# A change to a kernel

A Trainium2 kernel in raw Bass. Each change is traced through the code before it is run; then its result is given, and at the end why.

## The inputs

From the reference program:

~~~python
kernel_name = 'mk_conv_seq_d4_conv_nchw16_8d143f'
~~~

The reference program's inputs, by name, type and shape:

~~~text
x: float32 [8, 16, 512, 512]
L0_conv_w1: float32 [16, 16, 3, 3]
L0_conv_b1: float32 [16]
L0_conv_w2: float32 [16, 16, 3, 3]
L0_conv_b2: float32 [16]
L1_conv_w1: float32 [16, 16, 3, 3]
L1_conv_b1: float32 [16]
L1_conv_w2: float32 [16, 16, 3, 3]
L1_conv_b2: float32 [16]
L3_conv_w1: float32 [16, 16, 3, 3]
L3_conv_b1: float32 [16]
L3_conv_w2: float32 [16, 16, 3, 3]
L3_conv_b2: float32 [16]
~~~

## The kernel

This version passes the check below. Parts that the changes do not touch are left out, as marked.

~~~python
import numpy as np
import concourse.bass as bass
from concourse import mybir
from contextlib import ExitStack
F32 = mybir.dt.float32
F32R = mybir.dt.float32r
I32 = mybir.dt.int32
ALU = mybir.AluOpType
ACT = mybir.ActivationFunctionType
AX = mybir.AxisListType
C, H, W = 16, 512, 512
ROWS = 6
TILES = -(-(H + 1) // ROWS)
PAIR = 2 * C
LEAD = 2
BLK = 8
LOSS_TH = 10.0
FLAT_TH = 1e-6
MAGIC = 1.5 * 2.0**23
# ... lines 20 to 31 left out
def build_phase_a(nc, x, bands_d, bias_d, mask_d, x2, consts, gmax):
    images = x.shape[0]
# ... lines 34 to 36 left out
    XR, YR = 4, 8
    with ExitStack() as ctx:
        def sb(name, shape, dt=F32):
            return ctx.enter_context(nc.sbuf_tensor(name, shape, dt))
        def sem(name):
            return ctx.enter_context(nc.semaphore(name))
# ... lines 43 to 56 left out
        ps = [ctx.enter_context(nc.psum_tensor(f"ps{k}", [128, 2, W], F32)) for k in range(4)]
        params_in = sem("params_in")
        zeroed = sem("zeroed")
# ... lines 60 to 72 left out
        d_ready = sem("d_ready")
        tile_max_ready = sem("tile_max_ready")
        acc_done = sem("acc_done")
        max_ready = sem("max_ready")
        block = ctx.enter_context(nc.Block())
        N_ZERO = 13
        def steps(eng, step):
            for s in range(UA):
                step(s, s, lambda d, r, s=s: (s + d) // r)
            with eng.Fori(0, n_steps // UA - 1) as i:
                for j in range(UA, 2 * UA):
                    step(UA * i + j, j, lambda d, r, j=j: UA // r * i + (j + d) // r)
        @block.sync
        def _(sp):
            sp.dma_start(w_raw[:, :, :, :], bands_d).then_inc(params_in, 16)
            sp.dma_start(bias_t[:, :], bias_d).then_inc(params_in, 16)
            sp.dma_start(mask[:, :, :], mask_d[:, 0:4, 0:n_steps]).then_inc(params_in, 16)
            sp.wait_ge(zeroed, N_ZERO)
            sp.dma_start(x2[0:LEAD * C, :], zeros[0:LEAD * C, :]).then_inc(lead_stored, 16)
            def rows(b, h, k):
                return x[b, :, bass.ds(h, k), :].rearrange("c h w -> h c w")
            def load(n, slot, b, t, edge=None):
                sp.wait_ge(y_main, n + 1)
                top, low = xw[64:128, slot, :], xw[0:64, slot, :]
                if edge == "first":
                    sp.dma_start(top, zeros[64:128, 0:W]).then_inc(x_in[slot], 16)
                else:
                    sp.dma_start(top, rows(b, ROWS * t - 4, 4)).then_inc(x_in[slot], 16)
                if edge == "last":
                    sp.dma_start(xw[32:64, slot, :], zeros[32:64, 0:W]).then_inc(edge_zeroed, 16)
                    sp.wait_ge(edge_zeroed, 16 * (b + 1))
                    sp.dma_start(xw[0:32, slot, :], rows(b, ROWS * t, 2)).then_inc(x_in[slot], 16)
                else:
                    sp.dma_start(low, rows(b, ROWS * t, 4)).then_inc(x_in[slot], 16)
            with sp.Fori(0, images // 2) as u:
                for v in range(2):
                    b, first = 2 * u + v, TILES * v
                    n0 = 2 * TILES * u + first
                    load(n0, first % XR, b, 0, "first")
                    with sp.Fori(0, (TILES - 2) // XR) as i:
                        for j in range(1, XR + 1):
                            load(n0 + (XR * i + j), (first + j) % XR, b, XR * i + j)
                    last = TILES - 1
                    load(n0 + last, (first + last) % XR, b, last, "last")
            for n in range(n_tiles, n_steps + 1):
                load(n, n % XR, 0, 1)
            sp.wait_ge(lead_stored, 16)
        @block.gpsimd
        def _(pool):
            pool.memset(zeros[:, :], 0.0).then_inc(zeroed, 1)
            pool.memset(acc[:, :], 0.0).then_inc(zeroed, 1)
            pool.memset(ow[:, :, :], 0.0).then_inc(zeroed, 1)
            pool.memset(yw[:, :, :], 0.0).then_inc(zeroed, 1)
            pool.memset(hw[1][:, :, :], 0.0).then_inc(zeroed, 1)
            def step(s, at, _):
                if at >= 7:
# ... lines 129 to 135 stand in the diff
            steps(pool, step)
            pool.wait_ge(max_ready, 1)
            pool.partition_all_reduce(gmax[:, 1:2], gmax[:, 0:1], 128, bass.bass_isa.ReduceOp.max) \
                .then_inc(max_ready, 1)
            pool.wait_ge(max_ready, 2)
        @block.tensor
        def _(pe):
            pe.wait_ge(w_split, 2)
            def step(s, at, _):
                for k in range(4):
                    if at < 2 * k:
                        continue
                    n, r = s - 2 * k, (at - 2 * k) % 2
                    pe.wait_ge(lo_ready[k], n + 1)
                    if at - 2 * k >= 2:
                        if k in (0, 2):
                            pe.wait_ge(h_filled[k + 1], 2 * n - 3)
                        else:
                            pe.wait_ge(t_ready[k], n - 1)
                    out = ps[k][:, r, :]
                    for kw in range(3):
                        h, l = hi[k][:, r, kw:kw + W], lo[k][:, r, kw:kw + W]
                        pe.matmul(out, hi_w[:, k, kw, :], h, start=kw == 0, stop=False)
                        pe.matmul(out, hi_w[:, k, kw, :], l, start=False, stop=False)
                        last = pe.matmul(out, lo_w[:, k, kw, :], h, start=False, stop=kw == 2)
                    last.then_inc(conv_done[k], 1)
            steps(pe, step)
        @block.scalar
        def _(act):
            act.wait_ge(params_in, 48)
            nc.scalar.activation(hi_w[:, :, :, :], w_raw[:, :, :, :], ACT.Copy).then_inc(w_split, 1)
            def split_x(n, r, slot, rounds):
                act.wait_ge(x_in[slot], 32 * (rounds + 1))
                nc.scalar.activation(hi[0][:, r, 1:W + 1], xw[:, slot, :], ACT.Copy) \
                    .then_inc(hi_ready[0], 1)
            def relu_rows(k, n, at, s_pair):
                r = at % 2
                m, b = mask[:, k - 1, bass.ds(n, 1)], mbias[:, k - 1, bass.ds(n, 1)]
# ... lines 174 to 178 left out
                nc.scalar.activation(hw[k][:, r, :], ps[k - 1][:, r, :], ACT.Relu, scale=m, bias=b) \
                    .then_inc(h_filled[k], 1)
                if at >= 1:
                    nc.scalar.activation(hw[k][96:128, 1 - r, :], ps[k - 1][0:32, r, :], ACT.Relu,
                                         scale=m[0:32, :], bias=b[0:32, :]).then_inc(h_filled[k], 1)
            def affine_rows(k, n, at):
# ... lines 185 to 191 left out
                nc.scalar.activation(tw[k][:, r, :], ps[k][:, r, :], ACT.Identity,
                                     scale=mask[:, k, bass.ds(n, 1)],
                                     bias=mbias[:, k, bass.ds(n, 1)]).then_inc(t_ready[k], 1)
            act.wait_ge(zeroed, N_ZERO)
            split_x(0, 0, 0, 0)
            def step(s, at, quot):
# ... lines 198 to 203 left out
                if at >= 3:
                    n, r = s - 3, (at - 3) % YR
                    act.wait_ge(y_main, n + 2 + XR)
                    nc.scalar.activation(yw[64:96, r, :], yw[96:128, (r + 1) % YR, :], ACT.Copy) \
# ... lines 208 to 212 left out
                if at >= 7:
                    n = s - 7
                    act.wait_ge(o_ready, n + 1)
                    act.dma_start(x2[bass.ds((ROWS * n + LEAD) * C, ROWS * C), :],
                                  ow[0:96, (at - 7) % 2, :]).then_inc(o_stored[(at - 7) % 2], 16)
            act.wait_ge(w_split, 4)
            steps(act, step)
# ... lines 220 to 222 left out
        @block.vector
        def _(dve):
            for k in range(4):
                nc.vector.memset(hi[k][:, :, :].bitcast(F32), 0.0).then_inc(zeroed, 1)
                nc.vector.memset(lo[k][:, :, :].bitcast(F32), 0.0).then_inc(zeroed, 1)
            dve.wait_ge(params_in, 48)
            dve.wait_ge(w_split, 1)
            nc.vector.tensor_tensor(lo_w[:, :, :, :], w_raw[:, :, :, :],
                                    hi_w[:, :, :, :].bitcast(F32), ALU.subtract).then_inc(w_split, 1)
            for k in range(4):
                last = nc.vector.tensor_scalar(mbias[:, k, :], mask[:, k, :], bias_t[:, k:k + 1], None,
                                               ALU.mult)
                if k % 2:
                    last.then_inc(w_split, 1)
            dve.wait_ge(zeroed, N_ZERO)
            nc.vector.sem_inc(y_main, XR)
            def low_part(k, n, r, window):
                dve.wait_ge(hi_ready[k], n + 1)
                nc.vector.tensor_tensor(lo[k][:, r, 1:W + 1], window,
                                        hi[k][:, r, 1:W + 1].bitcast(F32), ALU.subtract) \
                    .then_inc(lo_ready[k], 1)
            def split(k, n, at, window, filled, count):
                r = at % 2
                dve.wait_ge(filled, count)
# ... lines 247 to 251 left out
            def step(s, at, quot):
# ... lines 253 to 256 left out
                if at >= 2:
                    n, r = s - 2, at % 2
                    dve.wait_ge(t_ready[1], n + 1)
                    nc.vector.tensor_tensor(yw[:, (at - 2) % YR, :], tw[1][:, r, :],
                                            xw[:, (at - 2) % XR, :], ALU.add).then_inc(y_main, 1)
# ... lines 262 to 267 left out
                if at >= 6:
                    n, r = s - 6, at % 2
                    dve.wait_ge(t_ready[3], n + 1)
                    if at >= 8:
                        dve.wait_ge(o_stored[r], 16 * quot(-6, 2))
                        dve.wait_ge(d_ready, n - 1)
                    nc.vector.tensor_tensor(ow[0:96, r, 1:W + 1], tw[3][0:96, r, :],
                                            yw[0:96, (at - 6) % YR, :], ALU.add).then_inc(o_ready, 1)
                if at >= 8:
                    n = s - 8
                    dve.wait_ge(d_ready, n + 1)
                    nc.vector.tensor_reduce(tile_max[0:96, at % UA:at % UA + 1], dw[0:96, at % 2, :],
                                            AX.X, ALU.max, apply_absolute_value=True) \
                        .then_inc(tile_max_ready, 1)
                    dve.wait_ge(tile_max_ready, n + 1)
                    a = acc[0:96, at % UA:at % UA + 1]
                    nc.vector.tensor_tensor(a, a, tile_max[0:96, at % UA:at % UA + 1],
                                            ALU.max).then_inc(acc_done, 1)
            steps(dve, step)
            dve.wait_ge(acc_done, n_steps - 8)
            nc.vector.tensor_reduce(gmax[:, 0:1], acc[:, :], AX.X, ALU.max).then_inc(max_ready, 1)
            dve.wait_ge(max_ready, 2)
def build_phase_q(nc, x2, rr, gmax):
    HB = H // BLK
# ... lines 292 to 455 stand in the diff
                    tt(coef[:, a, :, :], coef[:, a, :, :], tmp[:, :, :], ALU.subtract)
                    tt(coef[:, a, :, :], coef[:, a, :, :], over_c(sm(6)), ALU.mult)
                tt(tmp[:, :, :], coef[:, 0, :, :], over_c(s1), ALU.mult)
# ... lines 459 to 493 stand in the diff
    n_steps = steps_b(images)
    hi_w, lo_w, bias_t = consts
    XR = 4
    K0 = len(CONVS_A)
    with ExitStack() as ctx:
        def sb(name, shape, dt=F32):
            return ctx.enter_context(nc.sbuf_tensor(name, shape, dt))
        def sem(name):
            return ctx.enter_context(nc.semaphore(name))
        mask = sb("mask_b", [128, n_steps])
        mbias = sb("mbias_b", [128, n_steps])
        left = sb("left", [128, XR, W])
        fit = sb("fit", [128, XR, W])
        xw = sb("xw_b", [128, XR, W])
        hw = sb("hw_b", [128, 2, W])
        hi = [sb(f"hi_b{k}", [128, 2, W + 2], F32R) for k in range(2)]
        lo = [sb(f"lo_b{k}", [128, 2, W + 2], F32R) for k in range(2)]
        ow = sb("ow_b", [128, 2, W])
        ps = [ctx.enter_context(nc.psum_tensor(f"ps_b{k}", [128, 2, W], F32)) for k in range(2)]
        params_in = sem("params_in_b")
        ready = sem("ready_b")
        tile_in = [sem(f"tile_in{r}") for r in range(XR)]
# ... lines 516 to 522 left out
        block = ctx.enter_context(nc.Block())
        N_READY = 6
        def steps(eng, step):
            for s in range(UB):
                step(s, s, lambda d, r, s=s: (s + d) // r)
            with eng.Fori(0, n_steps // UB - 1) as i:
                for j in range(UB, 2 * UB):
                    step(UB * i + j, j, lambda d, r, j=j: UB // r * i + (j + d) // r)
        @block.sync
        def _(sp):
            sp.dma_start(mask[:, :], mask_d[:, 4, 0:n_steps]).then_inc(params_in, 16)
            def load(n, slot, g, t):
                sp.wait_ge(x_ready, n + 1)
                for buf, src, row, w in ((left, x2, g, W), (fit, rr, t, W)):
                    sp.dma_start(buf[96:128, slot, :], src[bass.ds(ROWS * C * row, PAIR), 0:w]) \
                        .then_inc(tile_in[slot], 16)
                    sp.dma_start(buf[0:96, slot, :], src[bass.ds(ROWS * C * row + PAIR, ROWS * C), 0:w]) \
                        .then_inc(tile_in[slot], 16)
            with sp.Fori(0, images // 2) as u:
                for v in range(2):
                    first = TILES * v
                    n0 = 2 * TILES * u + first
                    with sp.Fori(0, TILES // XR) as i:
                        for j in range(XR):
                            load(n0 + (XR * i + j), (first + j) % XR, n0 + (XR * i + j), XR * i + j)
                    for t in range(TILES // XR * XR, TILES):
                        load(n0 + t, (first + t) % XR, n0 + t, t)
            for n in range(n_tiles, n_steps + 2):
                load(n, n % XR, 0, 0)
        @block.gpsimd
        def _(pool):
            pool.memset(hw[:, :, :], 0.0).then_inc(ready, 1)
            def store(n, r, rounds, b, t, rows):
                pool.wait_ge(o_ready, n + 1)
                pool.dma_start(out[b, :, bass.ds(ROWS * t, rows), :].rearrange("c h w -> h c w"),
                               ow[0:rows * C, r, :]).then_inc(o_stored[r], 16)
            with pool.Fori(0, images) as b:
                with pool.Fori(0, TILES // 2 - 1) as i:
                    for r in range(2):
                        store(TILES * b + (2 * i + r), r, None, b, 2 * i + r, ROWS)
                for r in range(2):
                    t = TILES - 2 + r
                    store(TILES * b + t, r, None, b, t, min(ROWS, H - ROWS * t))
            for r in range(2):
                pool.wait_ge(o_stored[r], 16 * (n_tiles // 2))
        @block.tensor
        def _(pe):
            pe.wait_ge(ready, N_READY)
            def step(s, at, _):
                for k in range(2):
                    if at < 2 * k:
                        continue
                    n, r = s - 2 * k, at % 2
                    pe.wait_ge(lo_ready[k], n + 1)
                    if at - 2 * k >= 2:
                        if k == 0:
                            pe.wait_ge(h_filled, 2 * n - 3)
                        else:
                            pe.wait_ge(o_ready, n - 1)
                    o = ps[k][:, r, :]
                    for kw in range(3):
                        h, l = hi[k][:, r, kw:kw + W], lo[k][:, r, kw:kw + W]
                        pe.matmul(o, hi_w[:, K0 + k, kw, :], h, start=kw == 0, stop=False)
                        pe.matmul(o, hi_w[:, K0 + k, kw, :], l, start=False, stop=False)
                        last = pe.matmul(o, lo_w[:, K0 + k, kw, :], h, start=False, stop=kw == 2)
                    last.then_inc(conv_done[k], 1)
            steps(pe, step)
        @block.scalar
        def _(act):
            act.wait_ge(ready, N_READY)
            def split_x(n, r, slot):
                act.wait_ge(x_ready, n + 1 + XR)
                nc.scalar.activation(hi[0][:, r, 1:W + 1], xw[:, slot, :], ACT.Copy) \
                    .then_inc(hi_ready[0], 1)
            split_x(0, 0, 0)
            def step(s, at, quot):
                if at >= 1:
                    act.wait_ge(conv_done[0], s)
                split_x(s + 1, (at + 1) % 2, (at + 1) % XR)
                r = at % 2
                m, b = mask[:, bass.ds(s, 1)], mbias[:, bass.ds(s, 1)]
                if at >= 1:
                    act.wait_ge(h_filled, 2 * s - 1)
                if at >= 2:
                    act.wait_ge(lo_ready[1], s - 1)
                act.wait_ge(conv_done[0], s + 1)
                nc.scalar.activation(hw[:, r, :], ps[0][:, r, :], ACT.Relu, scale=m, bias=b) \
                    .then_inc(h_filled, 1)
                if at >= 1:
                    nc.scalar.activation(hw[96:128, 1 - r, :], ps[0][0:32, r, :], ACT.Relu,
                                         scale=m[0:32, :], bias=b[0:32, :]).then_inc(h_filled, 1)
            steps(act, step)
        @block.vector
        def _(dve):
            for k in range(2):
                nc.vector.memset(hi[k][:, :, :].bitcast(F32), 0.0).then_inc(ready, 1)
                nc.vector.memset(lo[k][:, :, :].bitcast(F32), 0.0).then_inc(ready, 1)
            dve.wait_ge(params_in, 16)
            nc.vector.tensor_scalar(mbias[:, :], mask[:, :], bias_t[:, K0:K0 + 1], None, ALU.mult) \
                .then_inc(ready, 1)
            dve.wait_ge(ready, N_READY)
            nc.vector.sem_inc(x_ready, XR)
            def layer_input(n, slot, rounds):
                dve.wait_ge(tile_in[slot], 64 * (rounds + 1))
                nc.vector.tensor_tensor(xw[:, slot, :], fit[:, slot, :], left[:, slot, :], ALU.add) \
                    .then_inc(x_ready, 1)
            def low_part(k, n, r, window):
                dve.wait_ge(hi_ready[k], n + 1)
                nc.vector.tensor_tensor(lo[k][:, r, 1:W + 1], window,
                                        hi[k][:, r, 1:W + 1].bitcast(F32), ALU.subtract) \
# ... lines 633 to 636 left out
            def step(s, at, quot):
                low_part(0, s + 1, (at + 1) % 2, xw[:, (at + 1) % XR, :])
                if at >= 1:
                    n, r = s - 1, (at - 1) % 2
                    dve.wait_ge(h_filled, 2 * n + 3)
                    if at >= 3:
                        dve.wait_ge(conv_done[1], n - 1)
                    nc.vector.tensor_copy(hi[1][:, r, 1:W + 1], hw[:, r, :]).then_inc(hi_ready[1], 1)
                    low_part(1, n, r, hw[:, r, :])
                if at >= 2:
                    n, r = s - 2, at % 2
                    dve.wait_ge(conv_done[1], n + 1)
                    if at >= 4:
                        dve.wait_ge(o_stored[r], 16 * quot(-2, 2))
                    nc.vector.scalar_tensor_tensor(ow[0:96, r, :], ps[1][0:96, r, :],
                                                   bias_t[0:96, K0 + 1:K0 + 2],
                                                   xw[0:96, (at - 2) % XR, :], ALU.add, ALU.add) \
                        .then_inc(o_ready, 1)
                    dve.wait_ge(o_ready, s - 1)
                layer_input(s + 2, (at + 2) % XR, quot(2, XR))
            steps(dve, step)
def build(nc, x, bands_d, bias_d, mask_d, out):
    images = x.shape[0]
    x2 = nc.dram_tensor("layer1_rows", [(LEAD + ROWS * (steps_a(images) - 7)) * C, W + 1], F32).ap()
    rr = nc.dram_tensor("layer2_rows", [(LEAD + ROWS * TILES) * C, W], F32).ap()
    with ExitStack() as ctx:
        hi_w = ctx.enter_context(nc.sbuf_tensor("hi_w", [128, N_CONV, 3, 128], F32R))
        lo_w = ctx.enter_context(nc.sbuf_tensor("lo_w", [128, N_CONV, 3, 128], F32R))
        bias_t = ctx.enter_context(nc.sbuf_tensor("bias_t", [128, N_CONV], F32))
        gmax = ctx.enter_context(nc.sbuf_tensor("gmax", [128, 2], F32))
        consts = (hi_w, lo_w, bias_t)
        build_phase_a(nc, x, bands_d, bias_d, mask_d, x2, consts, gmax)
        build_phase_q(nc, x2, rr, gmax)
        build_phase_b(nc, x2, rr, mask_d, out, consts)
def lay_out_bands(ws):
    bands = np.zeros((128, N_CONV, 3, 128), ws[0].dtype)
    for k, (w, (src, dst)) in enumerate(zip(ws, CONVS_A + CONVS_B)):
        for out_row in range(ROWS):
            for kh in range(3):
                row = out_row + kh
                p = PAIR * src[row // 2] + C * (row % 2)
                m = PAIR * dst[out_row // 2] + C * (out_row % 2)
# ... lines 679 to 682 left out
    for k, (b, (_, dst)) in enumerate(zip(bs, CONVS_A + CONVS_B)):
# ... lines 684 to 690 left out
    for k, (_, dst) in enumerate(CONVS_A + CONVS_B[:1]):
# ... lines 692 to 713 left out
~~~

## The check

Each version is built for the chip and then run in the instruction-level simulator with its race detector on. The run must end, and the outputs must be finite and agree with the reference within bounds. A version can fail by a data race, a semaphore race, a deadlock, NaN or inf, wrong values, a read of memory that it has not written, or a refusal by the build. The simulator fills memory that was never written with NaN and refuses most reads of bytes that still belong to an earlier tile.

## Change 1, to the kernel above

~~~diff
--- before.py
+++ after.py
@@ -129,7 +129,7 @@
                     n = s - 7
                     pool.wait_ge(o_ready, n + 1)
                     if at >= 8:
-                        pool.wait_ge(tile_max_ready, n - 1)
+                        pool.wait_ge(tile_max_ready, n)
                     r = (at - 7) % 2
                     pool.tensor_tensor(dw[0:96, r, :], ow[0:96, r, 1:W + 1], ow[0:96, r, 0:W],
                                        ALU.subtract).then_inc(d_ready, 1)
@@ -292,164 +292,265 @@
     HALF = W // 2
     WC = 32
     NB = WC // BLK
+    CB = C * NB
     NCH = HALF // WC
     RC = BLK * C
+    NPX = float(BLK * BLK)
     with ExitStack() as ctx:
         def sb(name, shape, dt=F32):
             return ctx.enter_context(nc.sbuf_tensor(name, shape, dt))
         def sem(name):
             return ctx.enter_context(nc.semaphore(name))
         xc = sb("xc", [128, RC, WC + 1])
-        d = sb("d", [128, RC, WC])
-        ta = sb("ta", [128, RC, WC])
-        tb = sb("tb", [128, RC, WC])
-        part = sb("part", [128, BLK, C * NB])
+        raw = sb("raw", [128, RC, WC])
+        d = sb("d", [128, 2, RC, WC], F32R)
+        prod = [sb(f"prod{a}", [128, RC, WC]) for a in range(2)]
+        fit = sb("fit_q", [128, 2, RC, WC])
+        miss = sb("miss", [128, RC, WC])
         mom = sb("mom", [128, 3, C, NB])
-        edge = sb("edge", [128, 2, BLK, 2 * NB])
+        ends = sb("ends", [128, 2, BLK, 2 * NB])
         ext = sb("ext", [128, 2, 2, NB])
+        flat = sb("flat", [128, 2, NB])
         coef = sb("coef", [128, 3, C, NB])
         cen = sb("cen", [128, 2, C, NB])
         tmp = sb("tmp", [128, C, NB])
         loss = sb("loss", [128, C, NB])
         keep = sb("keep", [128, C, NB])
-        small = sb("small", [128, 16, NB])
+        small = sb("small", [128, 8, NB])
         q = sb("q", [128, 8])
         zq = sb("zq", [128, W])
-        scales = sem("scales")
+        ident = sb("ident", [128, 128])
+        ident_r = sb("ident_r", [128, 128], F32R)
+        sums = [ctx.enter_context(nc.psum_tensor(f"sum{k}", [128, BLK, CB], F32)) for k in range(4)]
+        ready = sem("ready_q")
         chain = sem("chain")
         chunk_in = sem("chunk_in")
-        xc_free = sem("xc_free")
-        result = sem("result")
-        r_stored = sem("r_stored")
+        raw_ready = sem("raw_ready")
+        scaled = sem("scaled")
+        d_ready = sem("d_ready_q")
+        prod_ready = sem("prod_ready")
+        summed = sem("summed")
+        fit_ready = sem("fit_ready")
+        fit_scaled = sem("fit_scaled")
+        fit_rounded = sem("fit_rounded")
+        miss_ready = sem("miss_ready")
+        squared = sem("squared")
+        loss_summed = sem("loss_summed")
+        kept = sem("kept")
+        r_stored = [sem(f"r_stored{r}") for r in range(2)]
         pads = sem("pads")
-        zeroed = sem("zeroed_q")
-        sq_in, sq_out = sem("sq_in"), sem("sq_out")
         block = ctx.enter_context(nc.Block())
+        lsb, inv, magic, magic_lsb = q[:, 1:2], q[:, 2:3], q[:, 4:5], q[:, 5:6]
+        N_READY = 10
+        def chunks(eng, step):
+            step(0, 0, "first")
+            with eng.Fori(0, NCH // 2 - 1) as i:
+                for r in (1, 0):
+                    step(2 * i + 2 - r, r, None)
+            step(NCH - 1, 1, "last")
         @block.gpsimd
         def _(pool):
-            pool.memset(zq[:, :], 0.0).then_inc(zeroed, 1)
+            pool.memset(zq[:, :], 0.0).then_inc(ready, 1)
+            pool.memset(ident[:, :], 0.0).then_inc(ready, 1)
+            pool.wait_ge(ready, N_READY - 2)
+            pool.affine_select(out=ident[:, :], in_=ident[:, :], compare_op=ALU.not_equal, fill=1.0,
+                               base=0, pattern=[[-1, 128]], channel_multiplier=1).then_inc(ready, 1)
+            def step(n, r, edge):
+                pool.wait_ge(chunk_in, 32 * n + 32)
+                if edge != "first":
+                    pool.wait_ge(d_ready, n)
+                pool.tensor_tensor(raw[:, :, :], xc[:, :, 1:WC + 1], xc[:, :, 0:WC], ALU.subtract) \
+                    .then_inc(raw_ready, 1)
+            chunks(pool, step)
         @block.sync
         def _(sp):
-            sp.wait_ge(zeroed, 1)
+            sp.wait_ge(ready, N_READY)
             sp.dma_start(rr[0:LEAD * C, :], zq[0:LEAD * C, :]).then_inc(pads, 16)
             tail = (LEAD + H) * C
             sp.dma_start(rr[tail:tail + (TILES * ROWS - H) * C, :], zq[0:(TILES * ROWS - H) * C, :]) \
                 .then_inc(pads, 16)
             src = x2[LEAD * C:(LEAD + H) * C, :].rearrange("(hb rc) w -> hb rc w", rc=RC)
             dst = rr[LEAD * C:(LEAD + H) * C, :].rearrange("(hb rc) w -> hb rc w", rc=RC)
-            with sp.Fori(0, NCH) as i:
-                sp.wait_ge(xc_free, i + 1)
+            def load(n):
                 for half in range(2):
                     sp.dma_start(xc[HB * half:HB * (half + 1), :, :],
-                                 src[:, :, bass.ds(WC * i + HALF * half, WC + 1)]).then_inc(chunk_in, 16)
-                sp.wait_ge(result, i + 1)
+                                 src[:, :, bass.ds(WC * n + HALF * half, WC + 1)]).then_inc(chunk_in, 16)
+            load(0)
+            def step(n, r, edge):
+                if edge != "last":
+                    sp.wait_ge(raw_ready, n + 1)
+                    load(n + 1)
+                if edge != "first":
+                    store(n - 1, 1 - r)
+            def store(n, r):
+                sp.wait_ge(kept, n + 1)
                 for half in range(2):
-                    sp.dma_start(dst[:, :, bass.ds(WC * i + HALF * half, WC)],
-                                 d[HB * half:HB * (half + 1), :, :]).then_inc(r_stored, 16)
-            sp.wait_ge(r_stored, 32 * NCH)
+                    sp.dma_start(dst[:, :, bass.ds(WC * n + HALF * half, WC)],
+                                 fit[HB * half:HB * (half + 1), r, :, :]).then_inc(r_stored[r], 16)
+            chunks(sp, step)
+            store(NCH - 1, 1)
+            for r in range(2):
+                sp.wait_ge(r_stored[r], 32 * (NCH // 2 + r))
             sp.wait_ge(pads, 32)
         @block.scalar
         def _(act):
-            with act.Fori(0, NCH) as i:
-                act.wait_ge(sq_in, i + 1)
-                nc.scalar.activation(tb[:, :, :], tb[:, :, :], ACT.Square).then_inc(sq_out, 1)
+            def affine(t, s, b):
+                return nc.scalar.activation(t, t, ACT.Identity, scale=s, bias=b)
+            def scale_raw(n):
+                act.wait_ge(raw_ready, n + 1)
+                affine(raw[:, :, :], inv, magic).then_inc(scaled, 1)
+            def quantise_raw(n, r, later):
+                act.wait_ge(scaled, n + 1)
+                if later:
+                    act.wait_ge(kept, n - 1)
+                nc.scalar.activation(d[:, r, :, :], raw[:, :, :], ACT.Identity, scale=lsb,
+                                     bias=magic_lsb).then_inc(d_ready, 1)
+            act.wait_ge(ready, N_READY - 1)
+            nc.scalar.activation(ident_r[:, :], ident[:, :], ACT.Copy).then_inc(ready, 1)
+            scale_raw(0)
+            quantise_raw(0, 0, False)
+            def square(n):
+                act.wait_ge(miss_ready, n + 1)
+                nc.scalar.activation(miss[:, :, :], miss[:, :, :], ACT.Square).then_inc(squared, 1)
+            def step(n, r, edge):
+                if edge != "first":
+                    square(n - 1)
+                if edge != "last":
+                    scale_raw(n + 1)
+                if edge != "last":
+                    quantise_raw(n + 1, 1 - r, edge is None)
+                act.wait_ge(fit_ready, n + 1)
+                affine(fit[:, r, :, :], inv, magic).then_inc(fit_scaled, 1)
+                act.wait_ge(fit_scaled, n + 1)
+                affine(fit[:, r, :, :], lsb, magic_lsb).then_inc(fit_rounded, 1)
+            chunks(act, step)
+            square(NCH - 1)
+        @block.tensor
+        def _(pe):
+            pe.wait_ge(ready, N_READY)
+            def columns(out, t, unit):
+                cells = t.rearrange("p rc (b k) -> p (rc b) k", k=BLK)
+                for k in range(BLK):
+                    last = pe.matmul(out[:, :, :].rearrange("p r n -> p (r n)"), unit, cells[:, :, k],
+                                     start=k == 0, stop=k == BLK - 1)
+                return last
+            def sum_loss(n):
+                pe.wait_ge(squared, n + 1)
+                columns(sums[3], miss[:, :, :], ident[:, :]).then_inc(loss_summed, 1)
+            def step(n, r, edge):
+                if edge != "first":
+                    pe.wait_ge(fit_ready, n)
+                pe.wait_ge(d_ready, n + 1)
+                columns(sums[2], d[:, r, :, :], ident_r[:, :]).then_inc(summed, 1)
+                for a in range(2):
+                    pe.wait_ge(prod_ready, 2 * n + 1 + a)
+                    columns(sums[a], prod[a][:, :, :], ident[:, :]).then_inc(summed, 1)
+                if edge != "first":
+                    sum_loss(n - 1)
+            chunks(pe, step)
+            sum_loss(NCH - 1)
         @block.vector
         def _(dve):
             v = nc.vector
-            lsb, inv = q[:, 1:2], q[:, 2:3]
-            v.tensor_scalar(q[:, 0:1], gmax[:, 1:2], float(2.0**0.5), None, ALU.mult).then_inc(scales, 1)
-            dve.wait_ge(scales, 1)
+            v.tensor_scalar(q[:, 0:1], gmax[:, 1:2], float(2.0**0.5), None, ALU.mult).then_inc(ready, 1)
+            v.memset(magic, MAGIC).then_inc(ready, 1)
+            dve.wait_ge(ready, 4)
             v.tensor_scalar(q[:, 3:4].bitcast(I32), q[:, 0:1].bitcast(I32), 0x7F800000, None,
-                            ALU.bitwise_and).then_inc(scales, 1)
-            dve.wait_ge(scales, 2)
-            v.tensor_scalar(lsb, q[:, 3:4], 2.0**-6, None, ALU.mult).then_inc(scales, 1)
-            dve.wait_ge(scales, 3)
-            v.reciprocal(inv, lsb).then_inc(scales, 1)
-            dve.wait_ge(scales, 4)
-            v.sem_inc(xc_free, 1)
+                            ALU.bitwise_and).then_inc(ready, 1)
+            dve.wait_ge(ready, 5)
+            v.tensor_scalar(lsb, q[:, 3:4], 2.0**-6, None, ALU.mult).then_inc(ready, 1)
+            dve.wait_ge(ready, 6)
+            v.reciprocal(inv, lsb).then_inc(ready, 1)
+            v.tensor_scalar(magic_lsb, lsb, -MAGIC, None, ALU.mult).then_inc(ready, 1)
+            dve.wait_ge(ready, N_READY)
             def by_block(t):
-                t = t.rearrange("p c b -> p (c b)")
-                return t.rearrange("p (o n k) -> p o n k", o=1, k=1).broadcast_to([128, BLK, C * NB, BLK])
+                t = t.rearrange("p c b -> p (c b)").rearrange("p (o n k) -> p o n k", o=1, k=1)
+                return t.broadcast_to([128, BLK, CB, BLK])
             def cells(t):
                 return t.rearrange("p (r c) (b k) -> p r (c b) k", c=C, k=BLK)
-            def channel(t, c):
-                one = t.rearrange("p (r c) w -> p r c w", c=C)[:, :, c:c + 1, :]
-                return one.broadcast_to([128, BLK, C, WC])
             def rows(t):
                 return t.rearrange("p (r c) w -> p r c w", c=C)
             def over_c(t):
                 return t.broadcast_to([128, C, NB])
-            def chunk(i, count):
-                def then(ins):
-                    count[0] += 1
-                    ins.then_inc(chain, 1)
-                    dve.wait_ge(chain, count[0])
-                def tt(out, a, b, op):
-                    then(v.tensor_tensor(out, a, b, op))
-                def ts(out, a, s1, s2, op0, op1=None):
-                    if op1 is None:
-                        then(v.tensor_scalar(out, a, s1, None, op0))
-                    else:
-                        then(v.tensor_scalar(out, a, s1, s2, op0, op1))
-                def quantise(t, scratch):
-                    ts(scratch, t, inv, MAGIC, ALU.mult, ALU.add)
-                    ts(t, scratch, MAGIC, lsb, ALU.subtract, ALU.mult)
-                def block_sum(out, t):
-                    then(v.tensor_reduce(part[:, :, :], cells(t), AX.X, ALU.add))
-                    then(v.tensor_reduce(out.rearrange("p c b -> p (c b)"),
-                                         part[:, :, :].rearrange("p r n -> p n r"), AX.X, ALU.add))
-                D, A, B = d[:, :, :], ta[:, :, :], tb[:, :, :]
-                dve.wait_ge(chunk_in, 32 * i + 32)
-                dve.wait_ge(r_stored, 32 * i)
-                tt(D, xc[:, :, 1:WC + 1], xc[:, :, 0:WC], ALU.subtract)
-                v.sem_inc(xc_free, 1)
-                quantise(D, A)
+            count = [0]
+            def then(ins):
+                count[0] += 1
+                ins.then_inc(chain, 1)
+                dve.wait_ge(chain, count[0])
+            def tt(out, a, b, op):
+                then(v.tensor_tensor(out, a, b, op))
+            def ts(out, a, s1, op0, s2=None, op1=None):
+                if op1 is None:
+                    then(v.tensor_scalar(out, a, s1, None, op0))
+                else:
+                    then(v.tensor_scalar(out, a, s1, s2, op0, op1))
+            def sm(k):
+                return small[:, k:k + 1, :]
+            def products(n, r, later):
+                if later:
+                    dve.wait_ge(fit_ready, n)
+                dve.wait_ge(d_ready, n + 1)
+                D = rows(d[:, r, :, :].bitcast(F32))
                 for a in range(2):
-                    tt(rows(A), rows(D), channel(D, a), ALU.mult)
-                    block_sum(mom[:, a, :, :], A)
-                block_sum(mom[:, 2, :, :], D)
+                    v.tensor_tensor(rows(prod[a][:, :, :]), D,
+                                    D[:, :, a:a + 1, :].broadcast_to([128, BLK, C, WC]), ALU.mult) \
+                        .then_inc(prod_ready, 1)
+            def misses(n, r):
+                dve.wait_ge(fit_rounded, n + 1)
+                v.tensor_tensor(miss[:, :, :], d[:, r, :, :].bitcast(F32), fit[:, r, :, :],
+                                ALU.subtract).then_inc(miss_ready, 1)
+            def flatness(r):
+                base = rows(d[:, r, :, :].bitcast(F32))[:, :, 0:2, :] \
+                    .rearrange("p r c (b k) -> p r (c b) k", k=BLK)
                 for m, op in enumerate((ALU.max, ALU.min)):
-                    then(v.tensor_reduce(
-                        edge[:, m, :, :],
-                        rows(D)[:, :, 0:2, :].rearrange("p r c (b k) -> p r (c b) k", k=BLK), AX.X, op))
-                    then(v.tensor_reduce(ext[:, m, :, :].rearrange("p c b -> p (c b)"),
-                                         edge[:, m, :, :].rearrange("p r n -> p n r"), AX.X, op))
-                def sm(k):
-                    return small[:, k:k + 1, :]
+                    v.tensor_reduce(ends[:, m, :, :], base, AX.X, op).then_inc(chain, 1)
+                count[0] += 2
+                dve.wait_ge(chain, count[0])
+                for m, op in enumerate((ALU.max, ALU.min)):
+                    v.tensor_reduce(ext[:, m, :, :].rearrange("p c b -> p (c b)"),
+                                    ends[:, m, :, :].rearrange("p r n -> p n r"), AX.X, op) \
+                        .then_inc(chain, 1)
+                count[0] += 2
+                dve.wait_ge(chain, count[0])
                 tt(small[:, 0:2, :], ext[:, 0, :, :], ext[:, 1, :, :], ALU.subtract)
-                ts(small[:, 0:2, :], small[:, 0:2, :], FLAT_TH, None, ALU.is_lt)
-                tt(sm(0), sm(0), sm(1), ALU.mult)
-                ts(sm(0), sm(0), -1.0, 1.0, ALU.mult, ALU.add)
+                ts(small[:, 0:2, :], small[:, 0:2, :], FLAT_TH, ALU.is_lt)
+                tt(flat[:, r:r + 1, :], sm(0), sm(1), ALU.mult)
+            def coefficients(n, r):
+                dve.wait_ge(summed, 3 * n + 3)
+                for a in range(3):
+                    v.tensor_reduce(mom[:, a, :, :].rearrange("p c b -> p (c b)"),
+                                    sums[a][:, :, :].rearrange("p r n -> p n r"), AX.X, ALU.add) \
+                        .then_inc(chain, 1)
+                count[0] += 3
+                dve.wait_ge(chain, count[0])
                 s11, s12, s22 = mom[:, 0, 0:1, :], mom[:, 0, 1:2, :], mom[:, 1, 1:2, :]
                 s1, s2 = mom[:, 2, 0:1, :], mom[:, 2, 1:2, :]
-                n = float(BLK * BLK)
                 tt(sm(1), s11, s22, ALU.mult)
-                ts(sm(1), sm(1), n, None, ALU.mult)
+                ts(sm(1), sm(1), NPX, ALU.mult)
                 for x_, y_, z_, op in ((s12, s2, s1, ALU.add), (s1, s12, s2, ALU.add),
                                        (s1, s22, s1, ALU.subtract), (s11, s2, s2, ALU.subtract)):
                     tt(sm(2), x_, y_, ALU.mult)
                     tt(sm(2), sm(2), z_, ALU.mult)
                     tt(sm(1), sm(1), sm(2), op)
                 tt(sm(2), s12, s12, ALU.mult)
-                ts(sm(2), sm(2), n, None, ALU.mult)
+                ts(sm(2), sm(2), NPX, ALU.mult)
                 tt(sm(1), sm(1), sm(2), ALU.subtract)
-                ts(sm(1), sm(1), 0.0, None, ALU.is_equal)
+                ts(sm(1), sm(1), 0.0, ALU.is_equal)
                 for k, (x_, y_, s_) in enumerate(((s1, s1, s11), (s1, s2, s12), (s2, s2, s22))):
                     tt(sm(3 + k), x_, y_, ALU.mult)
-                    ts(sm(3 + k), sm(3 + k), -1.0 / n, None, ALU.mult)
-                    tt(sm(3 + k), sm(3 + k), s_, ALU.add)
+                    then(v.scalar_tensor_tensor(sm(3 + k), sm(3 + k), -1.0 / NPX, s_, ALU.mult, ALU.add))
                 c11, c12, c22 = sm(3), sm(4), sm(5)
                 tt(sm(6), c11, c22, ALU.mult)
                 tt(sm(7), c12, c12, ALU.mult)
                 tt(sm(6), sm(6), sm(7), ALU.subtract)
-                ts(sm(7), sm(6), 0.0, None, ALU.is_equal)
+                ts(sm(7), sm(6), 0.0, ALU.is_equal)
                 tt(sm(6), sm(6), sm(7), ALU.add)
                 then(v.reciprocal(sm(6), sm(6)))
                 g3 = mom[:, 2, :, :]
                 for a, s_ in enumerate((s1, s2)):
                     tt(tmp[:, :, :], g3, over_c(s_), ALU.mult)
-                    ts(tmp[:, :, :], tmp[:, :, :], -1.0 / n, None, ALU.mult)
-                    tt(cen[:, a, :, :], mom[:, a, :, :], tmp[:, :, :], ALU.add)
+                    then(v.scalar_tensor_tensor(cen[:, a, :, :], tmp[:, :, :], -1.0 / NPX,
+                                                mom[:, a, :, :], ALU.mult, ALU.add))
                 for a, own in enumerate((c22, c11)):
                     tt(coef[:, a, :, :], cen[:, a, :, :], over_c(own), ALU.mult)
                     tt(tmp[:, :, :], cen[:, 1 - a, :, :], over_c(c12), ALU.mult)
@@ -459,35 +560,55 @@
                 tt(coef[:, 2, :, :], g3, tmp[:, :, :], ALU.subtract)
                 tt(tmp[:, :, :], coef[:, 1, :, :], over_c(s2), ALU.mult)
                 tt(coef[:, 2, :, :], coef[:, 2, :, :], tmp[:, :, :], ALU.subtract)
-                ts(coef[:, 2, :, :], coef[:, 2, :, :], 1.0 / n, None, ALU.mult)
-                tt(keep[:, :, :], mom[:, 0, :, :], mom[:, 0, :, :], ALU.is_equal)
+                ts(coef[:, 2, :, :], coef[:, 2, :, :], 1.0 / NPX, ALU.mult)
+                tt(keep[:, :, :], mom[:, 2, :, :], mom[:, 2, :, :], ALU.is_equal)
                 tt(keep[:, :, :], keep[:, :, :], over_c(sm(1)), ALU.mult)
                 for a in range(3):
                     then(v.copy_predicated(coef[:, a, :, :], keep[:, :, :].bitcast(I32), mom[:, a, :, :]))
-                base_times(then, A, D, 0)
-                base_times(then, B, D, 1)
-                tt(A, A, B, ALU.add)
-                tt(cells(A), cells(A), by_block(coef[:, 2, :, :]), ALU.add)
-                quantise(A, B)
-                tt(B, D, A, ALU.subtract)
-                v.sem_inc(sq_in, 1)
-                dve.wait_ge(sq_out, i + 1)
-                block_sum(loss[:, :, :], B)
-                ts(loss[:, :, :], loss[:, :, :], LOSS_TH, None, ALU.is_le)
-                tt(keep[:, :, :], loss[:, :, :], over_c(sm(0)), ALU.mult)
-                then(v.copy_predicated(cells(D), by_block(keep[:, :, :].bitcast(I32)), cells(A)))
-                v.sem_inc(result, 1)
-            def base_times(then, out, D, a):
-                for r in range(BLK):
-                    shape = [128, C, NB, BLK]
-                    base = rows(D)[:, r, a:a + 1, :].rearrange("p c (b k) -> p c b k", k=BLK)
-                    o = rows(out)[:, r, :, :].rearrange("p c (b k) -> p c b k", k=BLK)
-                    p = coef[:, a, :, :].rearrange("p c (b k) -> p c b k", k=1)
-                    ins = v.tensor_tensor(o, base.broadcast_to(shape), p.broadcast_to(shape), ALU.mult)
-                then(ins)
-            with dve.Fori(0, NCH) as i:
-                chunk(i, [0])
+            def select(n, r):
+                dve.wait_ge(loss_summed, n + 1)
+                then(v.tensor_reduce(loss[:, :, :].rearrange("p c b -> p (c b)"),
+                                     sums[3][:, :, :].rearrange("p r n -> p n r"), AX.X, ALU.add))
+                ts(loss[:, :, :], loss[:, :, :], LOSS_TH, ALU.is_le)
+                ts(loss[:, :, :], loss[:, :, :], -1.0, ALU.mult, 1.0, ALU.add)
+                tt(loss[:, :, :], loss[:, :, :], over_c(flat[:, r:r + 1, :]), ALU.max)
+                v.copy_predicated(cells(fit[:, r, :, :]), by_block(loss[:, :, :].bitcast(I32)),
+                                  cells(d[:, r, :, :].bitcast(F32))).then_inc(kept, 1)
+                dve.wait_ge(kept, n + 1)
+            def fits(n, r, later):
+                if later:
+                    dve.wait_ge(r_stored[r], 16 * (n + r))
+                D = rows(d[:, r, :, :].bitcast(F32))
+                for out, a in ((fit[:, r, :, :], 0), (prod[0][:, :, :], 1)):
+                    for k in range(BLK):
+                        shape = [128, C, NB, BLK]
+                        base = D[:, k, a:a + 1, :].rearrange("p c (b k) -> p c b k", k=BLK)
+                        o = rows(out)[:, k, :, :].rearrange("p c (b k) -> p c b k", k=BLK)
+                        p = coef[:, a, :, :].rearrange("p c (b k) -> p c b k", k=1)
+                        v.tensor_tensor(o, base.broadcast_to(shape), p.broadcast_to(shape), ALU.mult) \
+                            .then_inc(chain, 1)
+                count[0] += 2 * BLK
+                dve.wait_ge(chain, count[0])
+                f = fit[:, r, :, :]
+                tt(f, f, prod[0][:, :, :], ALU.add)
+                v.tensor_tensor(cells(f), cells(f), by_block(coef[:, 2, :, :]), ALU.add) \
+                    .then_inc(fit_ready, 1)
+            def step(n, r, edge):
+                count[0] = 0
+                products(n, r, edge != "first")
+                if edge != "first":
+                    misses(n - 1, 1 - r)
+                flatness(r)
+                coefficients(n, r)
+                if edge != "first":
+                    select(n - 1, 1 - r)
+                fits(n, r, edge != "first")
                 dve.sem_clear(chain)
+            v.sem_inc(r_stored[1], 32)
+            chunks(dve, step)
+            count[0] = 0
+            misses(NCH - 1, 1)
+            select(NCH - 1, 1)
 def build_phase_b(nc, x2, rr, mask_d, out, consts):
     images = out.shape[0]
     n_tiles = images * TILES
~~~

### Trace

1. Hunks in order.
 - Hunk 1: phase A, gpsimd wait on `tile_max_ready`, `n - 1` to `n`; guards `dw` slots.
 - Hunk 2, buffers: phase Q gets `raw`, two-slot `d` (F32R), `prod`, `fit`, `miss`, `flat`, identities, four PSUM tensors `sums`, many semaphores.
 - Hunk 2, engines: subtraction to gpsimd, rounding and squaring to scalar, column sums to tensor, the rest to vector, stores from `fit`.
 - Hunk 3: tail of the coefficients, then `select`, `fits`, `step`, `chunks(dve, step)`.

2. Hunk 1: could the stricter wait stop the ring? Tile n is subtracted on gpsimd after `tile_max_ready` reaches n, that is after the max of tile n-1, at vector step s=n+7. That step writes `ow` for tile n+1 behind `d_ready, n` (its own `n - 1`), and waits `d_ready` for n again before the max. Both need only gpsimd tile n-1. Tile 1 waits for 1, given at step 8. The last tile, n_steps-8, waits for n_steps-8, the final count vector gives in step n_steps-1. No cycle.

3. Space. Large buffers per partition: `xc` 128*33*4 = 16896; `raw` 16384; `d`, `prod`, `fit` 32768 each; `miss` 16384; 147968 in all. The small ones add 6656. The shared weights depend on `N_CONV`, whose line is left out; at six, two tensors of 9216. About 173 KB against the roughly 208 KiB the Trainium skill gives in "SBUF — State Buffer". Each `sums` tensor is 8*64*4 = 2048 bytes, exactly one bank.

4. Start-up count, `N_READY = 10`. gpsimd gives 3 (two memsets, select), vector 6, scalar 1. Can a wait be met by other increments? Before vector's `wait_ge(ready, 4)` only two memsets on gpsimd and two vector instructions can increment, because `affine_select` waits for 8. Then 5 and 6 are vector's alone; reciprocal and `magic_lsb` make 8; the select makes 9; scalar waits 9 and makes 10. Every value has one set of increments. `ident` keeps 0 where p-j is not 0 and gets 1.0 on the diagonal.

5. Schedule: `chunks` gives n=0 r=0, then (1,1),(2,0)...(5,1),(6,0), then (7,1), so r=n%2 with NCH=8.
 Load: `load(n+1)` waits `raw_ready, n + 1`, after gpsimd read `xc`. gpsimd waits `chunk_in, 32*n + 32`; only one chunk's two DMAs are ever in flight, so 32 more means both have landed.

6. `raw`: gpsimd rewrites it after `d_ready, n`, which follows `quantise_raw(n-1)`. The in-place scaling is separated from the second activation by `scaled, n + 1`. Closed.

7. `d` slots. Scalar at step n writes chunk n+1 into slot 1-r, last holding n-1. Inside the function the wait is `kept, (n+1)-1` = n, met by `select(n-1)`. Are all readers finished by then? PE's and products' reads end before `summed`, which vector awaited; flatness and the `fits` base reads are awaited through `chain`; `misses(n-1)` precedes the square that leads to `loss_summed`; the predicated copy itself increments `kept`. At n=0 slot 1 is new and needs no wait; at n=1 the wait is 1.

8. Does that wait close a cycle? Scalar step n first does `square(n-1)`, needing `miss_ready, n` from vector step n, which needs `fit_rounded, n` from scalar step n-1. Vector then needs `summed, 3*n+3`: PE step n needs `fit_ready, n`, `d_ready, n+1` (scalar step n-1) and the two products. `sum_loss(n-1)` follows, needing `squared, n`, already given. So `kept` n arrives, scalar quantises n+1, then waits `fit_ready, n+1`. `scale_raw(n+1)` sits between and needs gpsimd step n+1, whose chunk SP loads in step n before its store. SP's preceding `store(n-2)` needs `kept, n-1`, from vector step n-1. Trips 0, 4 and 7 follow the same line; at 7 nothing is loaded or quantised, and the tails do loss, select and store of chunk 7.

9. `prod`: `fits` reuses `prod[0]` as scratch. PE finished it by `summed, 3*n + 3`; the next products come after `fit_ready, n`. `miss`: `misses(n-1)` writes after vector awaited `loss_summed, n-1` in its previous step.

10. PSUM. PE restarts sums 0 to 2 after `fit_ready, n`, later than vector's chained reductions of chunk n-1. `sums[3]` for n-1 is also behind it, so behind `select(n-2)`; the last one, chunk 7, sits behind `squared` 8, whose chain passes `select(6)`. The PSUM page says two engines must not meet in one bank and quadrant; each tensor has its own bank. Each group starts with `start=k == 0` in a bank no other open group uses. TensorE matmuls complete in order, as "TensorE: Matmul & The Clock Gate" states, so the increment on `last` covers all eight.

11. Operands. `cells[:, :, k]` is 128*4 = 512 columns, stride 8; output r,(c b) matches 8x64. F32 pairs with `ident`, F32R with `ident_r`; both F32R operands are written as F32R by activations. Vector reads one PSUM input per reduction; gpsimd reads none.

12. `r_stored`. Slot 0 needs 16n: n=2 gives 32, the two DMAs of chunk 0. Slot 1 needs 16(n+1): n=1 gives 32, from `v.sem_inc(r_stored[1], 32)`; n=3 gives 64; n=7 gives 128 = 32+3*32. The final waits are 128 and 160, both reached exactly. The increment is not a DMA's, and "DMA: Bandwidth & Descriptors" advises a semaphore that is 0 at first DMA use. Does this break the count? It precedes every store through `kept`, and all waits are full totals, so no partial sum can pass one. Whether the builder objects to the mix is not shown.

13. `chain`: each step restarts at count 0. Groups add 2, 2, 3 and 16 with matching waits; the final `fit_ready` instruction does not use it. Every chain increment is awaited before `sem_clear`.

14. Values. `inv` and `lsb` are powers of two, so `raw*inv+MAGIC` rounds once, and `y*lsb-MAGIC*lsb` is exact. Quantised values are integers below about 91 times `lsb`, representable with few bits, so F32R loses nothing; product sums stay under 2^24 units, so summing order is immaterial. `-1.0 / NPX` is a power of two, so the fused form agrees. The mask is max(1-(loss<=10), flat), the complement of the old keep; `fit` takes `d` there. `flat` has two slots matching r. All `ts` calls use the new argument order. Could the identity sum spread a NaN across partitions? Zero determinants are replaced before the reciprocal, and no non-finite source is seen.

15. Weighing: no fault follows from the printed lines. The riskiest new access is the overwrite of the `d` slot by `quantise_raw`, closed by `act.wait_ge(kept, n - 1)`. The remaining doubt is the mixed `r_stored[1]` semaphore and builder rules on the new operands. The forecast is a pass.

Verdict before the run: it passes the check (chance of passing: 84 in 100).

### Result

The version passed the check.

## Why change 1 passed

A near version deadlocked:

~~~text
DeadlockException: Deadlock detected!
simulate(): machine quiescent with 43 timeline(s) still parked — deadlock:
  core 0 I-2317: parked on SemWait { wait: SyncWait { sync_type: semaphore, id: 136, ant_name: Some("chunk_in"), wait_mode: sem_ge_reg, wait_value: None, wait_reg: Some("Pool_tmp_2314") }, receive_overhead_ns: 8 }
  core 0 I-2335: parked on SemWait { wait: SyncWait { sync_type: semaphore, id: 148, ant_name: Some("kept"), wait_mode: sem_ge_imm, wait_value: Some(1), wait_reg: None }, receive_overhead_ns: 0 }
[cut]
~~~

From that version to this one:

~~~diff
--- before.py
+++ after.py
@@ -381,4 +381,7 @@
                     sp.wait_ge(raw_ready, n + 1)
                     load(n + 1)
+                if edge != "first":
+                    store(n - 1, 1 - r)
+            def store(n, r):
                 sp.wait_ge(kept, n + 1)
                 for half in range(2):
@@ -386,4 +389,5 @@
                                  fit[HB * half:HB * (half + 1), r, :, :]).then_inc(r_stored[r], 16)
             chunks(sp, step)
+            store(NCH - 1, 1)
             for r in range(2):
                 sp.wait_ge(r_stored[r], 32 * (NCH // 2 + r))
@@ -410,8 +414,8 @@
                 nc.scalar.activation(miss[:, :, :], miss[:, :, :], ACT.Square).then_inc(squared, 1)
             def step(n, r, edge):
+                if edge != "first":
+                    square(n - 1)
                 if edge != "last":
                     scale_raw(n + 1)
-                if edge != "first":
-                    square(n - 1)
                 if edge != "last":
                     quantise_raw(n + 1, 1 - r, edge is None)
~~~

The easiest place to break was the loop through SP, gpsimd, scalar, tensor and vector. In scalar's `step`, `scale_raw(n + 1)` needs gpsimd to have subtracted chunk n+1, so SP must already have issued `load(n + 1)`. A store needs `kept`, which `select` gives one vector step later, after `square` and `sum_loss`.

The near version stored chunk n in SP's own step n, and scalar ran `scale_raw` before `square`. SP step 0 issued `load(1)` and waited for `kept` 1. That needs `select(0)`, hence `squared` 1, hence `square(0)` in scalar step 1. There `scale_raw(2)` came first and needed chunk 2, which SP loads only after that store. The message prints `kept` with `wait_value: Some(1)`, likely SP's first store, and `chunk_in` on a Pool register, likely gpsimd's wait for 96 at n=2.

Here SP stores one chunk behind, `store(n - 1, 1 - r)`, and `square(n - 1)` stands before `scale_raw(n + 1)`. Traced through the code, either edit alone opens this cycle; neither was run alone. The deciding rule comes from the code: each engine's program waits in order, so a wait must not precede work that its own release depends on.

On a chip. No chip run of this version is shown, and a pass in the simulator leaves that open.

The trace in hindsight. The forecast was right. Step 8 decided it: scalar "first does `square(n-1)`", and SP's earlier `store(n-2)` needs only `kept, n-1`.

Step 9 has a wrong value: "the next products come after `fit_ready, n`". After `fits` of chunk n, the next products are those of n+1, called with that index, so they wait for n+1; the value n was already met by chunk n-1. The ordering conclusion holds.

Step 15 named the `d` overwrite as riskiest, while the near run broke at the store and `square` order. The result settles, for the simulator, step 12's doubt about `v.sem_inc(r_stored[1], 32)` and step 15's about the builder and operands. Step 3 rested on a left-out `N_CONV`, as it said.

To carry over. When a loop is pipelined over several engines, check each engine's order of waits within a step: a wait for a late result, such as `kept` before a store, must not stand before the load that its producer's chain still needs.
